# A change to a kernel

A Trainium2 kernel in Tile for eight cores. Each change is traced through the code before it is run; then its result is given, and at the end why.

## The inputs

From the reference program:

~~~python
kernel_name = 'mk_seq_preln_d1_jaxref_r4_d5dede'
_drawn_inputs = setup_float32
def setup_float32(seed: int=0):
    np.random.seed(seed)
    _w = jnp.asarray
    def _L0_attn_setup():
        import math
        import jax, jax.numpy as jnp
        import numpy as np
        D_MODEL = 256
        N_HEADS = 16
        HEAD_DIM = D_MODEL // N_HEADS
        B, L = (1, 1024)
        def _slopes(n_heads):
            ratio = 2.0 ** (-8.0 / n_heads)
            return jnp.asarray([ratio ** (i + 1) for i in range(n_heads)], dtype=jnp.float32)
        key = jax.random.key(0)
        ks = jax.random.split(key, 5)
        scale = 1.0 / math.sqrt(D_MODEL)
        return {'x': jax.random.normal(ks[0], (B, L, D_MODEL), dtype=jnp.float32), 'q_w': jax.random.normal(ks[1], (D_MODEL, D_MODEL), dtype=jnp.float32) * scale, 'k_w': jax.random.normal(ks[2], (D_MODEL, D_MODEL), dtype=jnp.float32) * scale, 'v_w': jax.random.normal(ks[3], (D_MODEL, D_MODEL), dtype=jnp.float32) * scale, 'o_w': jax.random.normal(ks[4], (D_MODEL, D_MODEL), dtype=jnp.float32) * scale}
    _L0_attn_in = _L0_attn_setup()
    def _L0_ffn_setup():
        import jax, jax.numpy as jnp
        import numpy as np
        B, S, D, F, E = (8, 256, 256, 1024, 8)
        EPS = 1e-05
        key = jax.random.key(0)
        ks = jax.random.split(key, 4)
        s = 0.02
        return {'input_features': jax.random.normal(ks[0], (B, S, D), jnp.float32), 'centroids': jax.random.normal(ks[1], (E, D), jnp.float32) * 0.1, 'ln_g': jnp.ones((E, D), jnp.float32), 'ln_b': jnp.zeros((E, D), jnp.float32), 'w1': jax.random.normal(ks[2], (E, D, F), jnp.float32) * s, 'b1': jnp.zeros((E, F), jnp.float32), 'w2': jax.random.normal(ks[3], (E, F, D), jnp.float32) * s, 'b2': jnp.zeros((E, D), jnp.float32)}
    _L0_ffn_in = _L0_ffn_setup()
    _d = {'L0_attn_x': _L0_attn_in['x'], 'L0_attn_q_w': _L0_attn_in['q_w'], 'L0_attn_k_w': _L0_attn_in['k_w'], 'L0_attn_v_w': _L0_attn_in['v_w'], 'L0_attn_o_w': _L0_attn_in['o_w'], 'L0_ffn_centroids': _L0_ffn_in['centroids'], 'L0_ffn_ln_g': _L0_ffn_in['ln_g'], 'L0_ffn_ln_b': _L0_ffn_in['ln_b'], 'L0_ffn_w1': _L0_ffn_in['w1'], 'L0_ffn_b1': _L0_ffn_in['b1'], 'L0_ffn_w2': _L0_ffn_in['w2'], 'L0_ffn_b2': _L0_ffn_in['b2']}
    _x0 = _d['L0_attn_x']
    _d['L0_attn_x'] = jax.random.normal(jax.random.fold_in(jax.random.key(0), 1), (4, 1024, 256), dtype=_x0.dtype)
    del _x0
    return _d
def setup_float32(seed=0):
    import zlib
    import numpy as np
    out = dict(_drawn_inputs(seed))
    spreads = {'L0_ffn_ln_g': (1.0, 0.6),
     'L0_ffn_ln_b': (0.0, 0.8),
     'L0_ffn_b1': (0.0, 0.41),
     'L0_ffn_b2': (0.0, 0.1)}
    factors = {}
    for name, (base, spread) in spreads.items():
        noise = np.random.default_rng([zlib.crc32(name.encode()), seed]).standard_normal(out[name].shape)
        drawn = base * np.exp(spread * noise) if base else spread * noise
        out[name] = jnp.asarray(drawn.astype(out[name].dtype))
    for name, factor in factors.items():
        out[name] = (out[name] * factor).astype(out[name].dtype)
    return out
def setup_inputs():
    return {k: jnp.asarray(v).astype(jnp.bfloat16) for k, v in setup_float32(0).items()}
~~~

## The kernel

This version passes the check below. Parts that the changes do not touch are left out, as marked.

~~~python
import numpy as np
import ml_dtypes
import concourse.bass as bass
import concourse.tile as tile
from concourse import mybir
BF = mybir.dt.bfloat16
F32 = mybir.dt.float32
I16 = mybir.dt.int16
U32 = mybir.dt.uint32
A = mybir.ActivationFunctionType
# ... lines 11 to 19 stand in the diff
    return np.asarray(a, dtype=np.float32).astype(ml_dtypes.bfloat16)
def _const_tables():
# ... lines 22 to 28 stand in the diff
        kaux[32 * i + 16] = (k // 128) * 128
        kaux[32 * i + 17] = (k // 128) * 128
        kaux[32 * i + 18] = k % 128
# ... lines 32 to 34 left out
    qtab = np.zeros((2, 1024), np.float32)
    qtab[0, 0:512] = 1.0
    qtab[1, 0:512] = 2 * np.arange(512) + 64
    for h in range(NH):
        s = np.float32(4.0 * ratio ** (h + 1))
        hi = np.float32(_bf(s))
        lo = np.float32(_bf(s - hi))
        r = 512 + 32 * h
        qtab[0, r + 16 : r + 20] = [hi, lo, hi, lo]
        qtab[1, r + 20] = -s
    main = np.concatenate([ident, upper, ones, base], axis=1)
# ... lines 46 to 52 stand in the diff
    return _bf(main), _bf(kaux), _bf(qtab), _bf(mask), iota, _bf(lim)
def kernel(tc, ins, outs):
    nc = tc.nc
    V, S, T, G = nc.vector, nc.scalar, nc.tensor, nc.gpsimd
    x = ins["L0_attn_x"]
# ... lines 58 to 68 left out
    with (
        tc.tile_pool(name="cst", bufs=1) as cp,
        tc.tile_pool(name="wk", bufs=2) as wp,
        tc.tile_pool(name="ps", bufs=2, space=bass.MemoryType.PSUM) as pp,
    ):
# ... lines 74 to 77 left out
        xt = cp.tile([128, 8, 256], BF, name="xt")
# ... lines 79 to 91 left out
        nc.scalar.dma_start(wqn[:], ins["L0_attn_q_w"].rearrange("(a p) n -> p a n", p=128))
        nc.sync.dma_start(xt[:, 4:8], xr[:, 4:8])
        nc.sync.dma_start(qtab[0:2], qtab_d[:, :])
        nc.sync.dma_start(wv[:], ins["L0_attn_v_w"].rearrange("(a p) n -> p a n", p=128))
# ... lines 96 to 100 left out
        nc.sync.dma_start(ow[:], ins["L0_attn_o_w"].rearrange("(a p) n -> p a n", p=128))
        cent = cp.tile([8, 256], BF, name="cent")
        nc.sync.dma_start(cent[:], ins["L0_ffn_centroids"][:, :])
        gb = cp.tile([8, 2, 256], BF, name="gb")
        nc.sync.dma_start(gb[:, 0], ins["L0_ffn_ln_g"][:, :])
# ... lines 106 to 122 stand in the diff
        base2 = cm[:, 384:400]
        eps = cp.tile([128, 1], F32, name="eps")
        G.memset(eps[:], EPS)
        eps2 = cp.tile([128, 1], F32, name="eps2")
        G.memset(eps2[:], EPS * EPS)
# ... lines 128 to 141 left out
        gbT = cp.tile([128, 2, 2, 8], BF, name="gbT")
        gbF = cp.tile([128, 2, 2, 8], F32, name="gbF")
        b1T = cp.tile([128, 8, 8], F32, name="b1T")
# ... lines 145 to 151 stand in the diff
        pdi = [0]
        def next_pd():
            pdi[0] += 1
            return pds[(pdi[0] - 1) % NPD]
        MAKE = {
            "m": lambda: pm()[:],
# ... lines 158 to 165 stand in the diff
            pass
        ops = []
        def op(alts, fn, deps=(), reads=(), alloc=(), rel=0, mode="F", warm=True, boost=0, cols=None):
            o = Op()
            o.cols = (alts["PE"] * 1.9 if cols is None else cols) if "PE" in alts else 0
            o.alts, o.fn, o.alloc, o.rel, o.mode, o.warm, o.boost = alts, fn, alloc, rel, mode, warm, boost
            o.reads = [(r if isinstance(r, tuple) else (r, 0)) for r in reads if r is not None]
            o.deps = list(dict.fromkeys([d for d in deps if d is not None] + [r[0] for r in o.reads]))
            o.nuse = [0] * len(alloc)
            o.succ = []
            for p, i in o.reads:
                p.nuse[i] += 1
            for d in o.deps:
                d.succ.append(o)
            o.idx = len(ops)
            o.done = False
            ops.append(o)
            return o
        def cpy(e, dst, src):
            if e is S:
                S.copy(dst, src)
            else:
                e.tensor_copy(dst, src)
        def bank(t):
            return t if len(t.shape) == 2 else t[:, 0]
        ANY = ("m", "s")
        def f_pad(w, wn):
            def f(e, t):
                e.tensor_copy(w[:, :, :, 0:16], wn[:].rearrange("p a (h r) -> p a h r", r=16))
# ... lines 195 to 204 left out
        for q in range(4):
            mv = cp.tile([128, 2, 2], F32, name=f"mv{q}")
# ... lines 207 to 226 left out
            def f_tr(e, t, q=q):
                pt = bank(t[0]).bitcast(BF)[:, 0:512].rearrange("p (a n t) -> p a n t", a=2, n=2)
# ... lines 229 to 285 left out
        def f_ct(e, t):
            pt = bank(t[0]).bitcast(BF)
# ... lines 288 to 292 left out
        def f_cte(e, t):
            pt = bank(t[0]).bitcast(BF)
# ... lines 295 to 298 left out
        def f_ow(e, t):
            pt = bank(t[0]).bitcast(BF).rearrange("p (a n t) -> p a n t", a=2, n=4)
# ... lines 301 to 321 left out
        def f_xo(e, t):
            pt = bank(t[0]).bitcast(BF).rearrange("p (a n t) -> p a n t", a=2, n=4)
# ... lines 324 to 326 left out
        def f_xoe(e, t):
            cpy(e, xoT[:].rearrange("p a (n t) -> p a n t", n=4), bank(t[0]).bitcast(BF).rearrange("p (a n t) -> p a n t", a=2, n=4))
        c1 = op({"DVE": 540}, f_c1, rel=11000)
# ... lines 330 to 332 left out
        ct = op({"PE": 450}, f_ct, deps=[c4], alloc=(ANY,), mode="X", cols=0)
        cte = op({"DVE": 380}, f_cte, reads=[ct])
        owt = op({"PE": 280}, f_ow, alloc=(ANY,), rel=11000, cols=0)
        owe = op({"DVE": 331, "ACT": 478}, f_owe, reads=[owt])
        oc = op({"PE": 220}, f_oc, deps=[owe, cte], alloc=(ANY,), cols=64)
        oce = op({"DVE": 300}, f_oce, reads=[oc])
        ro = op({"DVE": 202, "POOL": 600}, f_ro, rel=11000)
        rx = op({"POOL": 930}, f_rx, rel=6000)
        rx2 = op({"DVE": 75}, f_rx2, deps=[rx, cte])
        xot = op({"PE": 540}, f_xo, alloc=(ANY,), rel=11000, cols=0)
        xoe = op({"DVE": 598, "ACT": 904}, f_xoe, reads=[xot])
# ... lines 344 to 350 stand in the diff
        f_oT = {}
        norms = {}
        for qc in range(4):
            j0 = 128 * qc
            for g in range(4):
                blocks = list(range(2 * qc))
                wl = [(True, blocks[:2])]
                if blocks[2:]:
                    wl.append((False, blocks[2:]))
# ... lines 360 to 389 left out
                def f_pv(e, t, parts=(), g=g, first=True):
# ... lines 391 to 394 left out
                    for n, (ex, fin, diag, i, pieces) in enumerate(parts):
# ... lines 396 to 398 left out
                        for hh in range(2):
                            for kb, c0 in reversed(todo):
                                T.matmul(av[:, 2 * i + hh], lhsT=t[1 + n][:, hh, c0 : c0 + 128], rhs=va[:, kb, 4 * g + 2 * i + hh], start=False, stop=False, skip_group_check=True)
# ... lines 402 to 404 left out
                for parts in cuts:
# ... lines 406 to 408 left out
                    if pv is None:
                        MBP = ("m",) if len(cuts) == 1 else ("s",)
                        pv = op({"PE": 40 + 25 * nmm}, fn, deps=dd, reads=[(p[0], 0) for p in parts], alloc=(MBP,), cols=68 + 17 * nmm)
                        last_pv = pv
                    else:
# ... lines 414 to 420 stand in the diff
                if g % 2:
                    a = g // 2
                    def f_ot(e, t, qc=qc, a=a):
                        T.transpose(bank(t[0]).bitcast(BF)[:, 0:128], onb[qc][:].rearrange("p h r -> p (h r)")[:, 128 * a : 128 * a + 128], ident)
                    def f_ote(e, t, qc=qc, a=a):
                        cpy(e, oTs[qc][:, a], bank(t[0]).bitcast(BF)[:, 0:128])
                    f_oT[qc, a] = (f_ot, f_ote)
# ... lines 428 to 466 stand in the diff
                    for a in range(2):
                        T.matmul(x1[:, 0:264], lhsT=xoT[:, a, js], rhs=rX[:, a], start=a == 0, stop=False, skip_group_check=True)
                        T.matmul(x1[:, 256:264], lhsT=xoT[:, a, js], rhs=cT[:, 1, a], start=False, stop=False, skip_group_check=True)
                def f_xl(e, t, qc=qc):
                    x1 = bank(t[0])
                    js = slice(128 * qc, 128 * qc + 128)
                    for a in range(2):
                        T.matmul(x1[:, 0:264], lhsT=oTs[qc][:, a], rhs=rO[:, a], start=a == 0, stop=False, skip_group_check=True)
                        T.matmul(x1[:, 256:264], lhsT=oTs[qc][:, a], rhs=ocl[:, a], start=False, stop=False, skip_group_check=True)
                    for a in range(2):
                        for i in range(2):
                            T.matmul(x1[:, 256:264], lhsT=xoT[:, a, js], rhs=cT[:, i, a], start=False, stop=(a, i) == (1, 1), skip_group_check=True)
                def f_xadd(e, t, qc=qc):
                    V.tensor_tensor(x1s[qc][:, 0:256], bank(t[0])[:, 0:256], xo[:, qc], OP.add)
# ... lines 481 to 502 left out
                def f_chb(e, t, c=c, mx=mx, ix=ix, oh=oh, qc=qc, mv=mv, st2=st2):
# ... lines 504 to 507 left out
                    V.bn_aggr(mv[:, c], st2[:])
                    V.tensor_scalar(oh[:, c], iota[:, 0:8], ix[:, c, 0:1], None, OP.is_equal)
                if qc < 3:
                    o_oh[c] = op({"DVE": 600}, f_ch, reads=xsrc, deps=[xl], boost=500)
                else:
                    o_oh[c] = op({"DVE": 760}, f_chb, reads=xsrc, deps=[xl], boost=500)
                def f_bst(e, t, c=c, mv=mv, st2=st2, qc=qc):
                    V.bn_stats(st2[:], x1s[qc][:, 0:256])
                    V.bn_aggr(mv[:, c], st2[:])
                bst = op({"DVE": 540}, f_bst, deps=[xe]) if qc < 3 else o_oh[c]
                def f_rr(e, t, c=c, mv=mv, rr=rr):
                    S.activation(rr[:, 1, c : c + 1], mv[:, c, 1:2], A.Ln, bias=eps2[:], scale=1.0 + EPS)
                    S.activation(rr[:, 1, c : c + 1], rr[:, 1, c : c + 1], A.Exp, scale=-0.5)
                def f_rr1(e, t, c=c, mv=mv, rr=rr):
                    S.activation(rr[:, 0, c : c + 1], mv[:, c, 1:2], A.Ln, bias=eps[:])
# ... lines 523 to 553 stand in the diff
                    V.tensor_scalar_add(mr[:, c, 1:2], r1, 1.0)
                    V.tensor_scalar(bs[:, c], x1s[qc][:, 0:256], mr[:, c, 1:2], mr[:, c, 0:1], OP.mult, OP.subtract)
                def f_a1(e, t, c=c, al=al, mx=mx, rr=rr):
                    V.tensor_tensor(al[:, c : c + 1], mx[:, c, 0:1], rr[:, 0, c : c + 1], OP.mult)
                def f_a2(e, t, c=c, al=al):
                    S.activation(al[:, c : c + 1], al[:, c : c + 1], A.Exp, scale=-1.0)
                def f_a3(e, t, c=c, al=al):
                    V.tensor_scalar(al[:, c : c + 1], al[:, c : c + 1], 1e30, 1.0, OP.min, OP.add)
                    V.reciprocal(al[:, c : c + 1], al[:, c : c + 1])
                sg["tok", c] = (f_xl, f_xadd, f_ch, f_bst, f_rr, f_rr1, f_rk, f_sl, f_x2n, f_bs, f_a1, f_a2, f_a3)
                sg["pt", c] = (f_pt, f_pte)
                o_bs[c] = op({"DVE": 600}, f_bs, deps=[orr, xe])
                a1 = op({"DVE": 71}, f_a1, deps=[orr, o_oh[c]])
                a2 = op({"ACT": 95}, f_a2, deps=[a1])
                o_al[c] = op({"DVE": 290}, f_a3, deps=[a2])
# ... lines 569 to 664 stand in the diff
            pr = xt[:, 1:5].rearrange("p a d -> p (a d)")
            prT = xn[:, 0:4].rearrange("p a d -> p (a d)").rearrange("p (b j) -> p b j", j=128)
            for h in range(NH):
                g, i = h // 4, h % 4
                rows = slice(32 * i, 32 * i + 32)
                for n0 in range(0, nk, 512):
                    n1 = min(n0 + 512, nk)
                    T.matmul(sc[:, n0:n1], lhsT=QT[rows, g, 128 * qc : 128 * qc + 128], rhs=KT[rows, g, n0:n1], start=True, stop=True)
                V.tensor_tensor(sc[:, nk - 256 : nk], sc[:, nk - 256 : nk], xt[:, 0], OP.min)
                V.reduce_max(flm[:, 0:1], sc[:, 0:nk], axis=AX.X)
                V.tensor_scalar_mul(flm[:, 1:2], flm[:, 0:1], -0.25)
                S.activation(pr[:, 0:nk], sc[:, 0:nk], A.Exp, bias=flm[:, 1:2], scale=0.25)
                pt = ps[:, 0].bitcast(BF).rearrange("p (b j) -> p b j", j=128)
                for b in range(nk // 128):
                    T.transpose(pt[:, b], pr[:, 128 * b : 128 * b + 128], ident)
                V.tensor_copy(prT[:, 0 : nk // 128], pt[:, 0 : nk // 128])
                av = ps[:, 1, 0:17]
                for b in range(nk // 128):
                    T.matmul(av, lhsT=prT[:, b], rhs=va[:, b, h], start=b == 0, stop=b == nk // 128 - 1)
                V.reciprocal(flm[:, 2:3], av[:, 16:17])
                V.tensor_scalar(onb[qc][:, h], av[:, 0:16], flm[:, 2:3], None, OP.mult)
            for a in range(2):
# ... lines 687 to 753 stand in the diff
                        f_xadd(V, bk)
                        f_ch(V, bk)
                        f_bst(V, ())
                        f_rr(S, ())
                        f_rr1(S, ())
                        f_rk(T, [ps[:, 0]])
                        f_sl(V, [ps[:, 0]])
                        f_x2n(V, ())
                        f_bs(V, ())
# ... lines 763 to 770 stand in the diff
        TICK, TICK0, ENTRY = 3413.3, 1519.0, 3060
        for o in reversed(ops):
            o.bl = min(o.alts.values()) + o.boost + max([p.bl + LAT for p in o.succ], default=0)
        class Rec:
            pass
        def build(slack, alpha, actbias, extra, target, noise, seed):
            rng = np.random.default_rng(seed)
            prio = {o: o.bl + noise * rng.standard_normal() for o in ops}
            free = {"PE": 1100, "ACT": 1400, "DVE": 2300, "POOL": 2000}
            mode = "F"
            hist = {r: [] for r in RINGS}
            R = {}
            ticks = {}
            schedule = []
# ... lines 785 to 811 left out
            while avail:
# ... lines 813 to 828 left out
                tmin, _, eng, dmin = min((b[1], -prio[o], b[2], b[3]) for b, o in cands)
                lim = tmin + max(slack, alpha * dmin)
                pick = max([(prio[o], -b[1], -o.idx, b, o) for b, o in cands if b[2] == eng and b[1] <= lim], key=lambda z: z[:3])
                b, o = pick[3], pick[4]
                _, start, e, d, rings = b
                r = Rec()
                r.nd = 0
                if e == "PE":
# ... lines 837 to 842 left out
                    mode = o.mode
# ... lines 844 to 875 left out
            if len(schedule) < len(ops):
                return None
            return max(R[o].finish for o in ops), schedule, R
# ... lines 879 to 883 left out
        _, schedule, R = bestrun
        for o in ops:
            o.eng, o.names, o.nd, o.start, o.finish = R[o].eng, R[o].names, R[o].nd, R[o].start, R[o].finish
        def emit(o):
            o.tiles = [MAKE[r]() for r in o.names]
            for _ in range(o.nd):
                T.matmul(bank(o.tiles[0])[:, 0:272], lhsT=zer[:, 0:128], rhs=zer[:], start=True, stop=True)
# ... lines 891 to 902 stand in the diff
~~~

## The check

Each version is built for the chip and then run in the instruction-level simulator with its race detector on. The run must end, and the outputs must be finite and agree with the reference within bounds. A version can fail by a data race, a semaphore race, a deadlock, NaN or inf, wrong values, a read of memory that it has not written, or a refusal by the build. The simulator fills memory that was never written with NaN and refuses most reads of bytes that still belong to an earlier tile. Tile gives a tile its slot at its first write; tiles of one tag take their slots in the order in which the code first writes them, while other ready work may be reordered; a deadlock over slots is found when the kernel is built.

## Change 1, to the kernel above

~~~diff
--- before.py
+++ after.py
@@ -11,9 +11,8 @@
 OP = mybir.AluOpType
 AX = mybir.AxisListType
 EPS = 1e-5
-SEGS = ((0, 2), (2, 4))
 NH = 16
-CAP = 64
+SEGS = (((0, 1), 64), ((2,), 32), ((3,), 32))
 def input_shard_spec():
     return {"L0_attn_x": (("core_a", "core_b"), None, None)}
 def _bf(a):
@@ -22,7 +21,8 @@
     ident = np.eye(128, dtype=np.float32)
     upper = np.triu(np.ones((128, 128), np.float32), 1)
     ones = np.ones((128, 128), np.float32)
-    base = np.tile(np.arange(8, dtype=np.float32) * (CAP / 128.0), (128, 2))
+    e8 = np.arange(8, dtype=np.float32)
+    base = np.tile(np.concatenate([e8 * (64 / 128.0), e8 * (32 / 128.0)]), (128, 1))
     kaux = np.zeros((128, 1024), np.float32)
     k = np.arange(1024)
     for i in range(4):
@@ -46,7 +46,7 @@
     kl = np.arange(128)[:, None]
     jj = np.arange(64)[None, :]
     mask = np.stack([(kl <= 2 * jj + c).astype(np.float32) for c in range(2)])
-    iota = np.tile(np.arange(8 * CAP, dtype=np.int16), (128, 1))
+    iota = np.tile(np.arange(512, dtype=np.int16), (128, 1))
     kk = np.arange(256)[None, :]
     jq = np.arange(128)[:, None]
     lim = np.stack([np.where(kk <= 2 * jq + c, 3e38, -3e38) for c in range(2)])
@@ -106,17 +106,21 @@
         nc.sync.dma_start(gb[:, 1], ins["L0_ffn_ln_b"][:, :])
         b1n = cp.tile([64, 128], BF, name="b1n")
         nc.sync.dma_start(b1n[:], ins["L0_ffn_b1"].rearrange("e (a p) -> (e a) p", p=128))
-        iota = cp.tile([128, 8 * CAP], I16, name="iota")
+        iota = cp.tile([128, 512], I16, name="iota")
         nc.sync.dma_start(iota[:], iota_d[:, :])
         b2r = cp.tile([128, 4, 256], BF, name="b2r")
         for hf in range(2):
             src = ins["L0_ffn_b2"].rearrange("(s h) d -> h s d", h=2)[hf : hf + 1]
             nc.sync.dma_start(b2r[64 * hf : 64 * hf + 64], src.broadcast_to([64, 4, 256]))
+        b2q = cp.tile([128, 2, 256], BF, name="b2q")
         w1 = cp.tile([128, 8, 2, 1024], BF, name="w1")
         w2 = cp.tile([128, 8, 8, 256], BF, name="w2")
         for e in range(0, 8, 2):
             nc.sync.dma_start(w1[:, e : e + 2], ins["L0_ffn_w1"][e : e + 2].rearrange("e (a p) f -> p e a f", p=128))
             nc.sync.dma_start(w2[:, e : e + 2], ins["L0_ffn_w2"][e : e + 2].rearrange("e (a p) d -> p e a d", p=128))
+        for q in range(4):
+            src = ins["L0_ffn_b2"].rearrange("(s h) d -> h s d", h=4)[q : q + 1]
+            nc.sync.dma_start(b2q[32 * q : 32 * q + 32], src.broadcast_to([32, 2, 256]))
         ident = cm[:, 0:128]
         upper = cm[:, 128:256]
         ones = cm[:, 256:384]
@@ -145,7 +149,6 @@
         rO = cp.tile([128, 2, 264], BF, name="rO")
         rX = cp.tile([128, 2, 264], BF, name="rX")
         ocl = cp.tile([128, 2, 8], BF, name="ocl")
-        NS = 8 * CAP // 128
         NPF = 6
         ENG = {"PE": T, "ACT": S, "DVE": V, "POOL": G}
         RINGS = {"m": 2, "s": 3, "pd": NPD, "pf": NPF, "h": 6, "xgt": 2}
@@ -158,8 +161,8 @@
             "s": lambda: pb()[:],
             "pd": next_pd,
             "pf": lambda: wp.tile([128, 2, 512], BF, name="pf", bufs=NPF),
-            "h": lambda: wp.tile([128, 8, CAP], BF, name="hb", bufs=RINGS["h"]),
-            "xgt": lambda: wp.tile([128, 8, CAP], BF, name="xgt", bufs=2),
+            "h": lambda: wp.tile([128, 512], BF, name="hb", bufs=RINGS["h"]),
+            "xgt": lambda: wp.tile([128, 512], BF, name="xgt", bufs=2),
         }
         TRIALS = [(60, 0.0, ab, ex, 3200, nz, sd) for sd in range(8) for ab in (0, 150) for ex in (0, 1) for nz in (0, 300, 600)]
         class Op:
@@ -344,7 +347,7 @@
         tables = [oce, ro, rx2, xoe]
         onb = [cp.tile([128, 16, 16], BF, name=f"on{qc}") for qc in range(4)]
         oTs = [cp.tile([128, 2, 128], BF, name=f"oT{qc}") for qc in range(4)]
-        recs = [cp.tile([128, 2, 16], F32, name=f"rec{k}") for k in range(2)]
+        recs = [cp.tile([128, 16], F32, name=f"rec{qc}") for qc in range(4)]
         x1s = [cp.tile([128, 264], F32, name=f"x1_{qc}") for qc in range(4)]
         last_exp = None
         otr_ev = {}
@@ -414,7 +417,7 @@
                         last_pv = op({"PE": 25 * nmm}, fn, deps=dd + [last_pv], reads=[(pv, 0)] + [(p[0], 0) for p in parts], cols=17 * nmm)
                 def f_n(e, t, qc=qc, g=g):
                     av = bank(t[0])[:, 0:68].rearrange("p (h r) -> p h r", r=17)
-                    rec = recs[qc // 2][:, qc % 2, 4 * g : 4 * g + 4]
+                    rec = recs[qc][:, 4 * g : 4 * g + 4]
                     V.reciprocal(rec, av[:, :, 16])
                     V.tensor_tensor(onb[qc][:, 4 * g : 4 * g + 4], av[:, :, 0:16], rec.unsqueeze(2).broadcast_to([128, 4, 16]), OP.mult)
                 norms[qc, g] = op({"DVE": 360}, f_n, reads=[pv], deps=[last_pv])
@@ -428,39 +431,41 @@
                     ot = op({"PE": 70}, f_ot, deps=[norms[qc, g - 1], norms[qc, g]], alloc=((ANY if qc == 3 else ("m",)),), cols=0)
                     otr_ev[qc, a] = op({"DVE": 131, "ACT": 160}, f_ote, reads=[ot])
         obs, obx, flvs = {}, {}, {}
-        fin_ops = {0: [], 1: []}
-        flag_ops = {}
-        flags = {}
+        fin_ops = {}
         segs = {}
         last_s1 = None
         f3 = None
-        for k in range(2):
-            MB = ("m",) if k == 0 else ANY
-            mx = cp.tile([128, 2, 8], F32, name=f"mx{k}")
-            ix = cp.tile([128, 2, 8], U32, name=f"ix{k}")
-            oh = cp.tile([128, 2, 8], BF, name=f"oh{k}")
-            mv = cp.tile([128, 2, 2], F32, name=f"mvx{k}")
-            rr = cp.tile([128, 2, 2], F32, name=f"rr{k}")
-            slot = cp.tile([128, 2], F32, name=f"slot{k}")
-            sl = cp.tile([128, 2, 8], F32, name=f"sl{k}")
-            perm = cp.tile([128, 2, 8 * CAP], BF, name=f"perm{k}")
-            xn2 = cp.tile([128, 2, 256], BF, name=f"xn2{k}")
-            bs = cp.tile([128, 2, 256], F32, name=f"bs{k}")
-            al = cp.tile([128, 2], F32, name=f"al{k}")
-            mr = cp.tile([128, 2, 2], F32, name=f"mr{k}")
-            pT = cp.tile([128, NS, 2, 128], BF, name=f"pT{k}")
-            xg = cp.tile([128, 2, 8, CAP], BF, name=f"xg{k}")
+        NSEG = len(SEGS)
+        for k, (qcs, cap) in enumerate(SEGS):
+            nq = len(qcs)
+            NS = 8 * cap // 128
+            final = k == NSEG - 1
+            fin_ops[k] = []
+            MB = ANY if final else ("m",)
+            mx = cp.tile([128, nq, 8], F32, name=f"mx{k}")
+            ix = cp.tile([128, nq, 8], U32, name=f"ix{k}")
+            oh = cp.tile([128, nq, 8], BF, name=f"oh{k}")
+            mv = cp.tile([128, nq, 2], F32, name=f"mvx{k}")
+            rr = cp.tile([128, 2, nq], F32, name=f"rr{k}")
+            slot = cp.tile([128, nq], F32, name=f"slot{k}")
+            sl = cp.tile([128, nq, 8], F32, name=f"sl{k}")
+            perm = cp.tile([128, nq, 8 * cap], BF, name=f"perm{k}")
+            xn2 = cp.tile([128, nq, 256], BF, name=f"xn2{k}")
+            bs = cp.tile([128, nq, 256], F32, name=f"bs{k}")
+            al = cp.tile([128, nq], F32, name=f"al{k}")
+            mr = cp.tile([128, nq, 2], F32, name=f"mr{k}")
+            pT = cp.tile([128, NS, nq, 128], BF, name=f"pT{k}")
+            xg = cp.tile([128, 2, 8, cap], BF, name=f"xg{k}")
             ysb = cp.tile([128, NS, 256], BF, name=f"ysb{k}")
-            obx[k] = cp.tile([128, 512 + 2 * k], BF, name=f"ob{k}")
-            ob = obx[k][:, 0:512].rearrange("p (c d) -> p c d", c=2)
-            fl = cp.tile([128, 40], BF, name=f"fl{k}")
+            b2t = b2r if cap == 64 else b2q
+            obx[k] = cp.tile([128, 256 * nq + 2 * final], BF, name=f"ob{k}")
+            ob = obx[k][:, 0 : 256 * nq].rearrange("p (c d) -> p c d", d=256)
+            fl = cp.tile([128, 16 * nq + 8], BF, name=f"fl{k}")
             flv = cp.tile([128, 1], F32, name=f"flv{k}")
             flvs[k] = flv
-            obs[k] = ob
-            sg = segs[k] = dict(oh=oh, slot=slot, ix=ix, perm=perm, xg=xg, bs=bs, al=al, ysb=ysb, ob=ob)
+            sg = segs[k] = dict(slot=slot, ix=ix, perm=perm, xg=xg, bs=bs, al=al, ob=ob)
             o_oh, o_perm, o_xn2, o_pT, o_bs, o_al = {}, {}, {}, {}, {}, {}
-            for c in range(2):
-                qc = 2 * k + c
+            for c, qc in enumerate(qcs):
                 def f_x1(e, t, qc=qc):
                     x1 = bank(t[0])
                     js = slice(128 * qc, 128 * qc + 128)
@@ -523,31 +528,31 @@
                     S.activation(rr[:, 0, c : c + 1], rr[:, 0, c : c + 1], A.Exp, scale=-0.5)
                 orr0 = op({"ACT": 430}, f_rr, deps=[bst])
                 orr = op({"ACT": 430}, f_rr1, deps=[bst])
-                def f_rk(e, t, c=c, oh=oh):
+                def f_rk(e, t, c=c, oh=oh, cap=cap):
                     pr = bank(t[0])
-                    T.matmul(pr[:, 0:8], lhsT=ones, rhs=base2[:, 0:8], start=True, stop=False, skip_group_check=True)
+                    T.matmul(pr[:, 0:8], lhsT=ones, rhs=base2[:, 0:8] if cap == 64 else base2[:, 8:16], start=True, stop=False, skip_group_check=True)
                     if c:
                         T.matmul(pr[:, 0:8], lhsT=ones, rhs=oh[:, 0], start=False, stop=False, skip_group_check=True)
                     T.matmul(pr[:, 0:8], lhsT=upper, rhs=oh[:, c], start=False, stop=True, skip_group_check=True)
                 def f_sl(e, t, c=c, oh=oh, sl=sl, slot=slot):
                     V.tensor_tensor(sl[:, c], bank(t[0])[:, 0:8], oh[:, c], OP.mult)
                     V.reduce_sum(slot[:, c : c + 1], sl[:, c], axis=AX.X)
-                def f_pm(e, t, c=c, perm=perm, slot=slot):
-                    V.tensor_scalar(perm[:, c], iota[:], slot[:, c : c + 1], None, OP.is_equal)
+                def f_pm(e, t, c=c, perm=perm, slot=slot, cap=cap):
+                    V.tensor_scalar(perm[:, c], iota[:, 0 : 8 * cap], slot[:, c : c + 1], None, OP.is_equal)
                 def f_x2n(e, t, c=c, xn2=xn2, mv=mv, rr=rr, qc=qc):
                     V.tensor_scalar(xn2[:, c], x1s[qc][:, 0:256], mv[:, c, 0:1], rr[:, 1, c : c + 1], OP.subtract, OP.mult)
                 rk = op({"PE": 80}, f_rk, deps=[o_oh[c], o_oh.get(0)], alloc=(MB,), cols=24)
                 slo = op({"DVE": 310}, f_sl, reads=[rk])
-                o_perm[c] = op({"DVE": 263}, f_pm, deps=[slo])
+                o_perm[c] = op({"DVE": 263 if cap == 64 else 195}, f_pm, deps=[slo])
                 o_xn2[c] = op({"DVE": 323}, f_x2n, deps=[orr0, xe])
-                def f_pt(e, t, c=c, perm=perm):
-                    pt = bank(t[0]).bitcast(BF)[:, 0:512].rearrange("p (s t) -> p s t", s=NS)
+                def f_pt(e, t, c=c, perm=perm, NS=NS):
+                    pt = bank(t[0]).bitcast(BF)[:, 0 : 128 * NS].rearrange("p (s t) -> p s t", s=NS)
                     for i in range(NS):
                         T.transpose(pt[:, i], perm[:, c, 128 * i : 128 * i + 128], ident)
-                def f_pte(e, t, c=c, pT=pT):
-                    cpy(e, pT[:, :, c], bank(t[0]).bitcast(BF)[:, 0:512].rearrange("p (s t) -> p s t", s=NS))
-                ptt = op({"PE": 280}, f_pt, deps=[o_perm[c]], alloc=(MB,), cols=0)
-                o_pT[c] = op({"DVE": 331, "ACT": 478}, f_pte, reads=[ptt])
+                def f_pte(e, t, c=c, pT=pT, NS=NS):
+                    cpy(e, pT[:, :, c], bank(t[0]).bitcast(BF)[:, 0 : 128 * NS].rearrange("p (s t) -> p s t", s=NS))
+                ptt = op({"PE": 70 * NS}, f_pt, deps=[o_perm[c]], alloc=(MB,), cols=0)
+                o_pT[c] = op({"DVE": 331, "ACT": 478} if NS == 4 else {"DVE": 200, "ACT": 265}, f_pte, reads=[ptt])
                 def f_bs(e, t, c=c, mr=mr, mv=mv, rr=rr, bs=bs, qc=qc):
                     r1 = rr[:, 0, c : c + 1]
                     V.tensor_tensor(mr[:, c, 0:1], mv[:, c, 0:1], r1, OP.mult)
@@ -569,96 +574,110 @@
             xg_ops = {}
             gops = []
             for d in range(2):
-                def f_g(e, t, d=d, xn2=xn2, perm=perm):
-                    for c in range(2):
-                        T.matmul(bank(t[0]), lhsT=xn2[:, c, 128 * d : 128 * d + 128], rhs=perm[:, c], start=c == 0, stop=c == 1)
+                def f_g(e, t, d=d, xn2=xn2, perm=perm, nq=nq, cap=cap):
+                    for c in range(nq):
+                        T.matmul(bank(t[0])[:, 0 : 8 * cap], lhsT=xn2[:, c, 128 * d : 128 * d + 128], rhs=perm[:, c], start=c == 0, stop=c == nq - 1)
                 sg["g", d] = f_g
-                go = op({"PE": 530}, f_g, deps=[o_xn2[0], o_xn2[1], o_perm[0], o_perm[1]], alloc=(MB,))
+                go = op({"PE": 530 if cap == 64 else 140}, f_g, deps=list(o_xn2.values()) + list(o_perm.values()), alloc=(MB,))
                 gops.append(go)
-                if k == 0:
-                    def f_gm(e, t, d=d):
-                        V.tensor_tensor(t[0][:], bank(t[1]).rearrange("p (e t) -> p e t", e=8), gbT[:, 0, d].unsqueeze(2).broadcast_to([128, 8, CAP]), OP.mult)
-                    def f_ga(e, t, d=d, xg=xg):
-                        e.tensor_tensor(xg[:, d], t[0][:], gbT[:, 1, d].unsqueeze(2).broadcast_to([128, 8, CAP]), OP.add)
-                    gm = op({"DVE": 602}, f_gm, reads=[go], deps=[cte], alloc=(("xgt",),))
-                    ga = op({"POOL": 1000, "DVE": 602}, f_ga, reads=[gm])
+                if not final:
+                    def f_gm(e, t, d=d, cap=cap):
+                        V.tensor_tensor(t[0][:, 0 : 8 * cap].rearrange("p (e t) -> p e t", e=8), bank(t[1])[:, 0 : 8 * cap].rearrange("p (e t) -> p e t", e=8), gbT[:, 0, d].unsqueeze(2).broadcast_to([128, 8, cap]), OP.mult)
+                    def f_ga(e, t, d=d, xg=xg, cap=cap):
+                        e.tensor_tensor(xg[:, d], t[0][:, 0 : 8 * cap].rearrange("p (e t) -> p e t", e=8), gbT[:, 1, d].unsqueeze(2).broadcast_to([128, 8, cap]), OP.add)
+                    gm = op({"DVE": 602 if cap == 64 else 335}, f_gm, reads=[go], deps=[cte], alloc=(("xgt",),))
+                    ga = op({"POOL": 1000, "DVE": 602} if cap == 64 else {"POOL": 625, "DVE": 335}, f_ga, reads=[gm])
                     for e_ in range(8):
                         xg_ops[d, e_] = ga
-            if k == 1:
+            if final:
                 for e_ in range(8):
                     for d in range(2):
-                        def f_ge(e, t, d=d, xg=xg, e_=e_):
-                            src = bank(t[0]).rearrange("p (e t) -> p e t", e=8)[:, e_]
+                        def f_ge(e, t, d=d, xg=xg, e_=e_, cap=cap):
+                            src = bank(t[0])[:, cap * e_ : cap * e_ + cap]
                             if e is S:
                                 S.activation(xg[:, d, e_], src, A.Identity, bias=gbF[:, 1, d, e_ : e_ + 1], scale=gbF[:, 0, d, e_ : e_ + 1])
                             else:
                                 V.tensor_scalar(xg[:, d, e_], src, gbF[:, 0, d, e_ : e_ + 1], gbF[:, 1, d, e_ : e_ + 1], OP.mult, OP.add)
-                        xg_ops[d, e_] = op({"DVE": 252, "ACT": 200}, f_ge, reads=[gops[d]], deps=[cte])
-            hr_ops = {}
+                        xg_ops[d, e_] = op({"DVE": 220, "ACT": 180}, f_ge, reads=[gops[d]], deps=[cte])
+            u_ops = []
             y_ops = []
-            for e_ in range(8):
-                def f_s1(e, t, e_=e_, xg=xg):
-                    phv = bank(t[0]).rearrange("p (a t) -> p a t", a=8)
-                    for a in range(8):
-                        for d in range(2):
-                            T.matmul(phv[:, a], lhsT=w1[:, e_, d, 128 * a : 128 * a + 128], rhs=xg[:, d, e_], start=d == 0, stop=d == 1)
-                def f_hb(e, t, e_=e_):
-                    V.tensor_tensor(t[1][:], bank(t[0]).rearrange("p (a t) -> p a t", a=8), b1T[:, e_].unsqueeze(2).broadcast_to([128, 8, CAP]), OP.add)
+            ne = 64 // cap
+            for u in range(8 // ne):
+                es = [ne * u + q for q in range(ne)]
+                def f_s1(e, t, es=es, xg=xg, cap=cap):
+                    for q, e_ in enumerate(es):
+                        for a in range(8):
+                            c0 = (8 * q + a) * cap
+                            for d in range(2):
+                                T.matmul(bank(t[0])[:, c0 : c0 + cap], lhsT=w1[:, e_, d, 128 * a : 128 * a + 128], rhs=xg[:, d, e_], start=d == 0, stop=d == 1)
+                def f_hb(e, t, es=es, cap=cap):
+                    b1v = b1T[:, es[0] : es[-1] + 1].rearrange("p e a -> p (e a)")
+                    n = 8 * len(es)
+                    V.tensor_tensor(t[1][:].rearrange("p (a t) -> p a t", a=n), bank(t[0]).rearrange("p (a t) -> p a t", a=n), b1v.unsqueeze(2).broadcast_to([128, n, cap]), OP.add)
                 def f_hr(e, t):
                     if e is S:
                         S.activation(t[0][:], t[0][:], A.Relu)
                     else:
                         V.tensor_scalar_max(t[0][:], t[0][:], 0.0)
-                sg["s1", e_] = (f_s1, f_hb, f_hr)
-                s1 = op({"PE": 540}, f_s1, deps=[xg_ops[0, e_], xg_ops[1, e_], last_s1], alloc=(MB, ("h",)), rel=14000 + 6200 * (e_ // 2))
+                sg["s1", u] = (f_s1, f_hb, f_hr)
+                s1 = op({"PE": 540 if cap == 64 else 810}, f_s1, deps=[xg_ops[d, e_] for d in range(2) for e_ in es] + [last_s1], alloc=(MB, ("h",)), rel=14000 + 6200 * (es[0] // 2), cols=1024)
                 last_s1 = s1
                 hb = op({"DVE": 602}, f_hb, reads=[(s1, 0), (s1, 1)])
                 hr = op({"DVE": 202, "ACT": 520}, f_hr, deps=[hb], reads=[(s1, 1)])
-                hr_ops[e_] = (s1, hr)
-                if e_ % 2:
-                    i = e_ // 2
-                    def f_s2(e, t, i=i, half=0):
+                u_ops.append((s1, hr))
+                if u % 2:
+                    i = u // 2
+                    def f_s2(e, t, i=i, half=0, cap=cap):
                         py = bank(t[0])
+                        per = 128 // cap
                         for a in range(4 * half, 4 * half + 4):
-                            for q in range(2):
-                                T.matmul(py[64 * q : 64 * q + 64, 0:256], lhsT=t[1 + q][:, a], rhs=w2[:, 2 * i + q, a], start=a == 0, stop=a == 7)
-                    hbs = [(hr_ops[e_ - 1][0], 1), (hr_ops[e_][0], 1)]
-                    hrs = [hr_ops[e_ - 1][1], hr_ops[e_][1]]
-                    sa = op({"PE": 540}, lambda e, t, f=f_s2: f(e, t, half=0), reads=hbs, deps=hrs, alloc=(MB,), rel=18000 + 6200 * i, mode="C", cols=2048)
+                            for q in range(per):
+                                c0 = (8 * (q % (per // 2)) + a) * cap
+                                T.matmul(py[cap * q : cap * q + cap, 0:256], lhsT=t[1 + q // (per // 2)][:, c0 : c0 + cap], rhs=w2[:, per * i + q, a], start=a == 0, stop=a == 7)
+                    hbs = [(u_ops[u - 1][0], 1), (u_ops[u][0], 1)]
+                    hrs = [u_ops[u - 1][1], u_ops[u][1]]
+                    sa = op({"PE": 540}, lambda e, t, f=f_s2: f(e, t, half=0), reads=hbs, deps=hrs, alloc=(MB,), rel=18000 + 6200 * (i * 64 // cap + 64 // cap - 1), mode="C", cols=2048)
                     sb = op({"PE": 540}, lambda e, t, f=f_s2: f(e, t, half=1), reads=[sa] + hbs, deps=hrs, mode="C", cols=2048)
-                    def f_y(e, t, i=i, ysb=ysb):
-                        V.tensor_tensor(ysb[:, i], bank(t[0])[:, 0:256], b2r[:, i], OP.add)
+                    def f_y(e, t, i=i, ysb=ysb, b2t=b2t):
+                        V.tensor_tensor(ysb[:, i], bank(t[0])[:, 0:256], b2t[:, i], OP.add)
                     sg["s2", i] = (f_s2, f_y)
                     y_ops.append(op({"DVE": 335}, f_y, reads=[sa], deps=[sb]))
-            for c in range(2):
-                def f_f(e, t, c=c, pT=pT, ysb=ysb, lo=0, hi=NS):
+            for c in range(nq):
+                def f_f(e, t, c=c, pT=pT, ysb=ysb, lo=0, hi=NS, NS=NS):
                     for i in range(lo, hi):
                         T.matmul(bank(t[0])[:, 0:256], lhsT=pT[:, i, c], rhs=ysb[:, i], start=i == 0, stop=i == NS - 1)
                 def f_o(e, t, c=c, al=al, bs=bs, ob=ob):
                     V.scalar_tensor_tensor(ob[:, c], bank(t[0])[:, 0:256], al[:, c : c + 1], bs[:, c], OP.mult, OP.add)
                 sg["f", c] = f_f
-                if k == 0:
-                    fo = op({"PE": 540}, f_f, deps=y_ops + [o_pT[c]], alloc=(MB,))
+                if not final:
+                    fo = op({"PE": 135 * NS}, f_f, deps=y_ops + [o_pT[c]], alloc=(MB,))
                     foe = fo
                 else:
-                    fo = op({"PE": 400}, lambda e, t, f=f_f: f(e, t, hi=NS - 1), deps=y_ops[:-1] + [o_pT[c]], alloc=(MB,))
-                    foe = op({"PE": 135}, lambda e, t, f=f_f: f(e, t, lo=NS - 1), deps=[y_ops[-1]], reads=[fo])
+                    fo = op({"PE": 135 * NS - 135}, lambda e, t, f=f_f, hi=NS - 1: f(e, t, hi=hi), deps=y_ops[:-1] + [o_pT[c]], alloc=(MB,))
+                    foe = op({"PE": 135}, lambda e, t, f=f_f, lo=NS - 1: f(e, t, lo=lo), deps=[y_ops[-1]], reads=[fo])
                 fin_ops[k].append(op({"DVE": 396}, f_o, reads=[fo], deps=[foe, o_bs[c], o_al[c]]))
-            def f_fl(e, t, k=k, fl=fl, oh=oh):
-                rc = recs[k][:].rearrange("p c h -> p (c h)")
-                V.tensor_scalar(fl[:, 0:32], rc, 2.0**-80, -64.0, OP.is_ge, OP.mult)
-                V.scalar_tensor_tensor(fl[:, 0:32], rc, 2.0**100, fl[:, 0:32], OP.is_le, OP.mult)
-                V.tensor_scalar_add(fl[:, 0:32], fl[:, 0:32], 64.5)
-                V.tensor_tensor(fl[:, 32:40], oh[:, 0], oh[:, 1], OP.add)
-            def f_fm(e, t, fl=fl):
-                T.matmul(bank(t[0])[:, 0:40], lhsT=ones, rhs=fl[:], start=True, stop=True)
-            def f_fg(e, t, k=k, flv=flv):
-                V.reduce_max(flv[:], bank(t[0])[:, 0:40], axis=AX.X)
-                if k:
-                    V.tensor_scalar(obx[1][:, 512:514], flv[:].broadcast_to([128, 2]), flvs[0][:, 0:1], CAP + 0.25, OP.max, OP.is_gt)
-            f1 = op({"DVE": 290}, f_fl, deps=[o_oh[0], o_oh[1]] + [norms[2 * k + c, g] for c in range(2) for g in range(4)])
+            def f_fl(e, t, qcs=qcs, fl=fl, oh=oh):
+                n = 16 * len(qcs)
+                for c, qc in enumerate(qcs):
+                    V.tensor_scalar(fl[:, 16 * c : 16 * c + 16], recs[qc][:], 2.0**-80, -1024.0, OP.is_ge, OP.mult)
+                    V.scalar_tensor_tensor(fl[:, 16 * c : 16 * c + 16], recs[qc][:], 2.0**100, fl[:, 16 * c : 16 * c + 16], OP.is_le, OP.mult)
+                V.tensor_scalar_add(fl[:, 0:n], fl[:, 0:n], 1024.0)
+                if len(qcs) == 2:
+                    V.tensor_tensor(fl[:, n : n + 8], oh[:, 0], oh[:, 1], OP.add)
+                else:
+                    V.tensor_copy(fl[:, n : n + 8], oh[:, 0])
+            def f_fm(e, t, fl=fl, nq=nq):
+                T.matmul(bank(t[0])[:, 0 : 16 * nq + 8], lhsT=ones, rhs=fl[:], start=True, stop=True)
+            def f_fg(e, t, k=k, flv=flv, nq=nq, cap=cap, final=final):
+                V.reduce_max(flv[:], bank(t[0])[:, 0 : 16 * nq + 8], axis=AX.X)
+                if k == 0:
+                    V.tensor_scalar_mul(flv[:], flv[:], 1.0 / cap)
+                else:
+                    dst = obx[k][:, 256 * nq : 256 * nq + 1] if final else flv[:]
+                    V.scalar_tensor_tensor(dst, flv[:], 1.0 / cap, flvs[k - 1][:], OP.mult, OP.max)
+            f1 = op({"DVE": 130 + 140 * nq}, f_fl, deps=list(o_oh.values()) + [norms[qc, g] for qc in qcs for g in range(4)])
             f2 = op({"PE": 40}, f_fm, deps=[f1], alloc=(MB,), cols=40)
-            f3 = op({"DVE": 75 + 75 * k}, f_fg, reads=[f2], deps=[f3])
+            f3 = op({"DVE": 150}, f_fg, reads=[f2], deps=[f3])
         def slow_attention(ps, qc):
             nk = 256 * (qc + 1)
             sc = ps.rearrange("p b n -> p (b n)")
@@ -687,67 +706,75 @@
                 f_ot, f_ote = f_oT[qc, a]
                 f_ot(T, [ps[:, 0]])
                 f_ote(V, [ps[:, 0]])
-        def slow_experts(ps, k):
+        def slow_experts(ps, k, passes):
+            qcs, cap = SEGS[k]
+            nq, ne = len(qcs), 64 // cap
             sg = segs[k]
             slot, perm, xg, bs, al = sg["slot"], sg["perm"], sg["xg"], sg["bs"], sg["al"]
             b0, b1 = ps[:, 0], ps[:, 1]
-            hbuf = [xt[:, 1 + 2 * q : 3 + 2 * q].rearrange("p a d -> p (a d)").rearrange("p (a t) -> p a t", t=CAP) for q in range(2)]
-            rank, inr, sp = flm[:, 4:6], flm[:, 6:8], flm[:, 8:10]
+            hbuf = [xt[:, 1 + 2 * q : 3 + 2 * q].rearrange("p a d -> p (a d)") for q in range(2)]
+            rank, inr, sp = (flm[:, 4 + 2 * z : 4 + 2 * z + nq] for z in range(3))
             V.tensor_copy(rank, sg["ix"][:, :, 0])
-            V.scalar_tensor_tensor(rank, rank, -float(CAP), slot[:], OP.mult, OP.add)
-            for p in range(256 // CAP):
-                lo = p * CAP
+            V.scalar_tensor_tensor(rank, rank, -float(cap), slot[:], OP.mult, OP.add)
+            for p in passes:
+                lo = p * cap
                 V.tensor_scalar(inr, rank, lo - 0.5, None, OP.is_ge)
-                V.scalar_tensor_tensor(inr, rank, lo + CAP - 0.5, inr, OP.is_le, OP.mult)
+                V.scalar_tensor_tensor(inr, rank, lo + cap - 0.5, inr, OP.is_le, OP.mult)
                 V.tensor_scalar_add(sp, slot[:], 1.0 - lo)
                 V.tensor_tensor(sp, sp, inr, OP.mult)
                 V.tensor_scalar_add(sp, sp, -1.0)
-                for c in range(2):
-                    V.tensor_scalar(perm[:, c], iota[:], sp[:, c : c + 1], None, OP.is_equal)
+                for c in range(nq):
+                    V.tensor_scalar(perm[:, c], iota[:, 0 : 8 * cap], sp[:, c : c + 1], None, OP.is_equal)
                     f_pt, f_pte = sg["pt", c]
                     f_pt(T, [b0])
                     f_pte(V, [b0])
                 for d in range(2):
                     sg["g", d](T, [b0])
                     for e_ in range(8):
-                        V.tensor_scalar(xg[:, d, e_], b0[:, CAP * e_ : CAP * e_ + CAP], gbF[:, 0, d, e_ : e_ + 1], gbF[:, 1, d, e_ : e_ + 1], OP.mult, OP.add)
-                for e_ in range(8):
-                    f_s1, f_hb, f_hr = sg["s1", e_]
-                    h = hbuf[e_ % 2]
+                        V.tensor_scalar(xg[:, d, e_], b0[:, cap * e_ : cap * e_ + cap], gbF[:, 0, d, e_ : e_ + 1], gbF[:, 1, d, e_ : e_ + 1], OP.mult, OP.add)
+                for u in range(8 // ne):
+                    f_s1, f_hb, f_hr = sg["s1", u]
+                    h = hbuf[u % 2]
                     f_s1(T, [b0, h])
                     f_hb(V, [b0, h])
                     f_hr(V, [h])
-                    if e_ % 2:
-                        f_s2, f_y = sg["s2", e_ // 2]
+                    if u % 2:
+                        f_s2, f_y = sg["s2", u // 2]
                         f_s2(T, [b1] + hbuf, half=0)
                         f_s2(T, [b1] + hbuf, half=1)
                         f_y(V, [b1])
-                for c in range(2):
+                for c in range(nq):
                     sg["f", c](T, [b1])
                     V.scalar_tensor_tensor(bs[:, c], b1[:, 0:256], al[:, c : c + 1], bs[:, c], OP.mult, OP.add)
             V.tensor_copy(sg["ob"], bs[:])
         flm = cp.tile([128, 16], F32, name="flm")
-        evs = [cp.tile([128, 8, 512 + 2 * k], BF, name=f"ev{k}") for k in range(2)]
+        fli = cp.tile([128, 3], mybir.dt.int32, name="fli")
+        evs = [cp.tile([128, 8, obx[k].shape[1]], BF, name=f"ev{k}") for k in range(NSEG)]
         def send(k):
             ev = evs[k]
+            qcs = SEGS[k][0]
+            nq = len(qcs)
             with tc.collective(replica_groups=[list(range(8))], shared_outs=[ev[:]], sems=1) as ccx:
                 (recv,) = ccx.sems
                 ccx.remote_dma_broadcast_einops(ev[:], obx[k][:], remote_sem=recv, repeat="R p f -> S p R f")
                 ccx.wait_inc(recv, 16, acquire=[ev[:]])
             dst = out.rearrange("b (n p c) d -> b c p n d", p=128, c=2)
             for r in range(8):
-                (nc.sync if r % 2 == 0 or k == 0 else nc.scalar).dma_start(dst[r // 2, r % 2, :, 2 * k : 2 * k + 2], ev[:, r, 0:512].rearrange("p (n d) -> p n d", n=2))
+                (nc.scalar if r % 2 and k == NSEG - 1 else nc.sync).dma_start(dst[r // 2, r % 2, :, qcs[0] : qcs[0] + nq], ev[:, r, 0 : 256 * nq].rearrange("p (n d) -> p n d", n=nq))
         def recompute():
             ps = pb()[:]
             nc.sync.dma_start(xt[:, 0], lim_d[bass.ds(par_s, 1)].rearrange("c p j -> p (c j)"))
-            flag = cp.tile([128, 1], mybir.dt.int32, name="flag")
-            V.reduce_max(flag[:], evs[1][:, :, 512], axis=AX.X)
-            rv = nc.values_load(flag[0:1, 0:1], min_val=0, max_val=1)
-            with tc.If(rv > 0):
-                for k in range(2):
-                    for c in range(2):
-                        slow_attention(ps, 2 * k + c)
-                    for c in range(2):
+            fmax = flm[:, 12:13]
+            V.reduce_max(fmax, evs[-1][:, :, 256], axis=AX.X)
+            for z, lim in enumerate((1.0, 2.0, 8.0)):
+                V.tensor_scalar(fli[:, z : z + 1], fmax, lim, None, OP.is_gt)
+            redo, more, range_ = (nc.values_load(fli[0:1, z : z + 1], min_val=0, max_val=1) for z in range(3))
+            with tc.If(redo > 0):
+                with tc.If(range_ > 0):
+                    for qc in range(4):
+                        slow_attention(ps, qc)
+                for k, (qcs, _) in enumerate(SEGS):
+                    for c in range(len(qcs)):
                         f_xl, f_xadd, f_ch, f_bst, f_rr, f_rr1, f_rk, f_sl, f_x2n, f_bs, f_a1, f_a2, f_a3 = segs[k]["tok", c]
                         bk = [ps[:, 1]]
                         f_xl(T, bk)
@@ -763,8 +790,11 @@
                         f_a1(V, ())
                         f_a2(S, ())
                         f_a3(V, ())
-                    slow_experts(ps, k)
-                for k in range(2):
+                    slow_experts(ps, k, (0, 1))
+                with tc.If(more > 0):
+                    for k in range(NSEG):
+                        slow_experts(ps, k, (2, 3))
+                for k in range(NSEG):
                     send(k)
         LAT = 185
         SAME = {"PE": 0, "DVE": 130, "ACT": 145, "POOL": 130}
@@ -891,12 +921,12 @@
             o.fn(ENG[o.eng], o.tiles + [p.tiles[i] for p, i in o.reads])
         ET = mybir.EngineType
         last_pool = max(i for i, o in enumerate(schedule) if o.eng == "POOL")
-        last_a = max(max(schedule.index(o) for o in fin_ops[0]), last_pool)
+        pos = {k: max([last_pool] + [schedule.index(o) for o in fin_ops[k]]) for k in range(NSEG - 1)}
         with tc.manual_schedule(engines={ET.PE, ET.Activation, ET.DVE, ET.Pool}):
-            for o in schedule[: last_a + 1]:
+            for i, o in enumerate(schedule):
                 emit(o)
-            send(0)
-            for o in schedule[last_a + 1 :]:
-                emit(o)
-        send(1)
+                for k in pos:
+                    if pos[k] == i:
+                        send(k)
+        send(NSEG - 1)
         recompute()
~~~

### Trace

1. Hunks in order.
 - Constants: `SEGS` becomes three (blocks, cap) pairs; `CAP` goes.
 - `base`: columns 0:8 scaled for 64, 8:16 for 32. `iota` stays 512 wide.
 - New `b2q` [128,2,256] and four DMAs. `NS` leaves the outer scope.
 - `hb` and `xgt` become flat [128,512]. `recs` becomes four [128,16] tiles.
 - Segment loop: tiles sized by `nq`, `cap`, `NS`; `obx[k]` is `256 * nq + 2 * final` wide.
 - Rank, permutation, transposes, gather, expert units (two experts per unit at cap 32), second matmul, combine and flag are all re-indexed.
 - Slow path takes `passes`; `fli` holds three flags; nested `tc.If`.
 - `evs` has three entries; outside the slow path `send` runs three times, two of them at `pos[k]`.

2. Rank. `base2[:, 8:16]` holds e·0.25, exact in bf16; 128 ones give 32e. For k=1, nq=1, so c=0 skips the `oh[:, 0]` term; start is on the base matmul, stop on `upper`. Slot = 32e + rank, below 256 without overflow, and `iota[:, 0 : 8 * cap]` is 256 wide. These agree.

3. Permutation transposes: cap 32 gives NS=2, `[:, 0 : 128 * NS]` = 256 bf16 viewed (2,128), copied to `pT[:, :, 0]` of [128,2,1,128]. NS, cap and perm are bound as defaults, so later segments do not alter earlier closures.

4. Gather: `f_g` writes 256 columns, start and stop both true at nq=1. `f_gm` writes and `f_ga` reads the same 256 columns of the 512-wide `xgt`. The unwritten half of that slot is never read. In the final segment `f_ge` reads `cap*e_` columns up to 256.

5. First expert matmul at cap 32: u=0 takes experts 0,1; u=3 takes 6,7. c0 = (8q+a)·32 runs 0, 32, ..., 480, filling 512 fp32, one bank. Does each start destroy earlier columns? The Trainium skill's PSUM page says it clears bits over the bank but not data; each group's d=0,1 pair is consecutive, so nothing later accumulates on a cleared column. `f_hb` sees 16 groups; `b1T[:, es[0] : es[-1] + 1]` flattens as (e a), the order of c0. All 512 columns of `hb` are written before `f_hr`.

6. Second matmul at cap 32: per=4, i=0 takes units 0 and 1. q=0: t[1], columns a·32; q=1: t[1], (8+a)·32; q=2,3: t[2]. Weight index 4i+q, so i=1,q=3 gives expert 7. Outputs land at partitions 0, 32, 64, 96. Could four open groups in one bank clear each other between `half=0` and `half=1`? The zero region is bank × quadrant and each q has its own quadrant, so the starts at a=0 stay apart. Partition 96 is one of the legal column tiles on the TensorE page. Row 32q+r of tile i is slot 128i+32q+r = 32(4i+q)+r, matching step 2.

7. Bias: `b2q[32q:32q+32, s]` takes row 4s+q from `(s h) d -> h s d` with h=4. i is 0 or 1, inside the two rows. The DMA writes all partitions before `f_y` by Tile's tracking.

8. Combine: for the final segment NS=2, `fo` does i=0 and `foe` does i=1, with start and stop correctly placed. `f_o` writes `ob[:, 0]`, columns 0:256 of `obx[2]`.

9. Flag arithmetic. Good reciprocal: -1024·1+1024 = 0; bad: 1024. Count lanes follow at n:n+8. `fl` is 16·nq+8 wide: 40 or 24, all written. Normalised: count 33 at cap 32 gives 1.03125, exact in bf16; bad values give at least 16, above 8.0, while counts reach at most 4. The chain through `deps=[f3]` orders `flvs[0]`, `flvs[1]`. The thresholds 1, 2 and 8 close correctly.

10. Width of the flag in the message. `obx[2]` has 256 + 2 = 258 columns. `dst = obx[k][:, 256 * nq : 256 * nq + 1]` writes column 256 only. Who writes column 257? `f_o` and the slow path's `V.tensor_copy(sg["ob"], bs[:])` reach only 0:256. The removed line wrote `obx[1][:, 512:514]` through `broadcast_to([128, 2])`, covering both. The printed segment code has no memset of `obx`.

11. Who reads column 257? `ccx.remote_dma_broadcast_einops(ev[:], obx[k][:], ...)` takes the whole tile, 258 columns, on all 128 partitions. The tile is in `cst` with bufs=1 under its own name and is first written by `f_o` or `f_fg`, so those two bytes per partition have no earlier writer under this tile. `send(NSEG - 1)` runs unconditionally. The broadcast therefore carries 2 never-written bytes per partition into `ev[:, r, 257]`.

12. Does the unwritten value reach an output? The output DMAs read `ev[:, r, 0 : 256 * nq]`, and the reduction reads column 256. Nothing computes with 257, so values and outputs stay right; the fault is the read itself, made by a DMA. The check lists such a read as a failure; whether a pure copy of it is refused decides the case.

13. Sends 0 and 1. `obx[0]` is 512 wide, `obx[1]` 256, both filled by `f_o`. `pos[k]` is the last of `fin_ops[k]` and the last Pool op, so both are complete in emission order; each collective has its own `recv`. Destination `qcs[0] : qcs[0] + nq` gives blocks 0:2, 2:3, 3:4, covering the four.

14. Slow path: passes (0,1) reach rank 127 at cap 64 and 63 at cap 32; (2,3) reach 255 and 127, covering all tokens. `rank, inr, sp` use flm 4:10, clear of column 12. `hbuf` is flat 512 as `f_hb` and `f_s2` expect. `fli` is fully written before the loads.

15. Space: `b2q` adds 1 KiB per partition; `evs` total 8192+4096+4128 bytes, equal to 8192+8224. `perm` shrinks by 1 KiB. Growth is small. Lines 481 to 502 and 785 to 875 are left out and are not guessed at.

16. Weighing: routing, PSUM groups and flags all agree. The one defect is column 257 of `obx[2]`, read by the last broadcast on every schedule though no line writes it. The forecast is a failure by a read of unwritten memory; the remaining doubt is that a harmless copy of those bytes may be let through.

Verdict before the run: it reads memory that it has not written, or goes out of bounds (chance of passing: 40 in 100).

### Result

The version read memory that it had not written, or went out of bounds.

~~~text
concourse.bass_interp.WorkerFailure: Worker process crashed during simulation: 1 (exit code 1), 2 (exit code 1), 3 (exit code 1), 4 (exit code 1), 5 (exit code 1), 6 (exit code 1), 8 (exit code 1)
Worker 1 raised RuntimeError: Attempt to read data for sbuf tensor ob2_277 (id: 133) accessed memory that's partially uninitialized
(The other workers' errors are in this exception's `raised`, and on stderr.)
~~~

## Trying a fix

Steps 10 and 11 found this fault: the message's `ob2_277` is `obx[2]`, whose 258 columns `send(NSEG - 1)` reads while 257 is unwritten. A repair can supply that column; widening the flag write keeps the message width and needs no extra instruction.

~~~diff
--- before.py
+++ after.py
@@ -674,6 +674,6 @@
                     V.tensor_scalar_mul(flv[:], flv[:], 1.0 / cap)
                 else:
-                    dst = obx[k][:, 256 * nq : 256 * nq + 1] if final else flv[:]
-                    V.scalar_tensor_tensor(dst, flv[:], 1.0 / cap, flvs[k - 1][:], OP.mult, OP.max)
+                    dst = obx[k][:, 256 * nq : 256 * nq + 2] if final else flv[:]
+                    V.tensor_scalar(dst, flv[:].broadcast_to([128, 2]) if final else flv[:], 1.0 / cap, flvs[k - 1][:, 0:1], OP.mult, OP.max)
             f1 = op({"DVE": 130 + 140 * nq}, f_fl, deps=list(o_oh.values()) + [norms[qc, g] for qc in qcs for g in range(4)])
             f2 = op({"PE": 40}, f_fm, deps=[f1], alloc=(MB,), cols=40)
~~~

`f_o` fills columns 0:256 and the flag write now fills 256:258, so all 258 columns have a writer before the last broadcast. Column 256 keeps its value, and no tile changes size. The removed line used the same broadcast input with a per-partition scalar; here the immediate comes first, a small risk. The larger risk is a second fault hidden in the left-out lines or in the three sends, which the crash came too early to show. Chance of passing: 85 in 100.

The patched version passed the check.

The run confirms that the wider flag write is enough: the broadcast read is accepted, and the check passes without a second fault. The patched version was not run on a chip. The patch cures the fault at its source, adds no instruction and gives up no part of the change. The allocation `256 * nq + 2 * final` is another place: one column fewer would also match the narrow write, so a repair need not supply column 257, but no run tested that width.

## Why change 1 failed

The rule that decides the case is that every byte a broadcast with `repeat=`, as here, reads needs an earlier write, even a byte that no receiver uses. It comes from the check's text, and the run confirms that a pure copy is not exempt. Before the change, `flv[:].broadcast_to([128, 2])` gave both extra columns a writer.

On a chip, not run, the two stray bytes per partition would land in `ev[:, r, 257]`. The output DMAs take `0 : 256 * nq` and the reduction takes column 256, so nothing uses them: only the checker objects.

The trace in hindsight. The forecast was right, by the right cause. Steps 10 and 11 decided it, and both hold.

Step 12 left open whether a pure copy of unused bytes would be let through; the result settles that it is refused.

To carry over. When a change narrows a write into a buffer that a DMA or broadcast sends whole, compare the written columns with the allocated width, padding included.
